# A change to a kernel

A Trainium2 kernel in raw Bass. Each change is traced through the code before it is run; then its result is given, and at the end why.

## The kernel

This version passes the check below.

~~~python
from contextlib import ExitStack
import concourse.bass as bass
from concourse import mybir
ALU = mybir.AluOpType
ACT = mybir.ActivationFunctionType
AX_X = mybir.AxisListType.X
F32 = mybir.dt.float32
I32 = mybir.dt.int32
U32 = mybir.dt.uint32
P = 128
BANK = 512
GF = 8
GS = GF // 2
T_RING = 3
SHARED_RING = 6
TURNED_RING = 8
BURST = 4
SUM_LAG = 5
LAST_SUM_LAG = 2
QUAD = 32
ORDER = ("first second",
         "turned0 cross0 turned0 cross0 first second",
         "turned0 cross1 turned0 turned1 cross0 turned1 turned0 turned1 first second",
         "turned0 cross1 turned2 turned0 cross1 turned2 cross0 turned1 turned2 turned0 cross1 turned2 first second")
PAUSE_AFTER = 4
EVAC_LEAD_0 = 2
EVAC_LEAD = 1
LAYER_LEAD = 1
DVE_SHARE = {"cross": 7, "first": 7, "second": 7}
LAST_SHARE = {30: 9, 31: 11}
K_LEAD = 3
TR_STEP = (-4, -2, 4, 15)
Z_STEP = 6
MLP_STEP = {("l1", 0): (1, 11), ("l1", 1): (1, 17), ("l1", 2): (1, 21), ("l1", 3): (2, 2),
            ("l2", 0): (2, 11), ("l2", 1): (2, 18), ("l3", 0): (2, 23)}
LAST_STEP = {("l1", 0): (1, 10), ("l1", 1): (1, 13), ("l1", 2): (1, 16), ("l1", 3): (1, 18),
             ("l2", 0): (1, 21), ("l2", 1): (1, 23), ("l3", 0): (1, 26)}
def plan(fields):
    slots = []
    for h in range(fields // GF):
        f = [GF * h + x for x in range(GF)]
        n = 0
        for word in ORDER[h].split():
            if word[:-1] in ("cross", "turned"):
                kind, g, a = word[:-1], int(word[-1]), n // h
                new, old = f[2 * a:2 * a + 2], [GF * g + x for x in range(GF)]
                n += 1
                if kind == "cross":
                    slots.append(((kind, g, h, a), [[(new[x], j) for j in old] for x in (0, 1)]))
                else:
                    slots.append(((kind, g, h, a), [[(i, j) for i in old[x::2] for j in new] for x in (0, 1)]))
            elif word == "first":
                slots.append(((word, h, h, GS - 1), [[(i, j) for i in (f[x], f[x + 2]) for j in f[4:8]] for x in (0, 1)]))
            else:
                slots.append(((word, h, h, GS - 1),
                              [[(f[i + 4 * k], f[j + 4 * k]) for k in (0, 1) for i, j in ((2, 1), (0, 2), (0, 3))],
                               [(f[i + 4 * k], f[j + 4 * k]) for k in (0, 1) for i, j in ((1, 0), (3, 1), (3, 2))]]))
    return slots
def bank_of(kind, x):
    return 1 - x if kind == "second" else x
def placed(kind, halves):
    return halves[1] + halves[0] if kind == "second" else halves[0] + halves[1]
def runs(pairs):
    out = []
    for m, (i, _) in enumerate(pairs):
        if out and out[-1][0] == i:
            out[-1][2] += 1
        else:
            out.append([i, m, 1])
    return out
def z_columns(slots):
    at, k, columns = 0, 0, []
    for (kind, *_), halves in slots:
        n = len(halves[0]) + len(halves[1])
        if kind == "turned":
            columns.append([2 * P + q % 2 * P + q // 2 * QUAD + 2 * k + j for q in range(n // 2) for j in (0, 1)])
            k += 1
        else:
            columns.append(list(range(at, at + n)))
            at += n
    return columns, list(range(at, 2 * P))
def dlrm_tower(nc, dense, ids, tables, W1, b1, W2, b2, W3, KT, out):
    B, DC = dense.shape
    NF = len(tables)
    D = tables[0].shape[1]
    H1, H2 = W2.shape
    TILES = B // P
    NP = NF * (NF - 1) // 2
    GROUPS = NF // GF
    KC = W1.shape[0] // P
    M1, M2 = H1 // P, H2 // P
    SLOTS = plan(NF)
    NS = len(SLOTS)
    SIZE = [len(halves[0]) + len(halves[1]) for _, halves in SLOTS]
    K_AT = [sum(SIZE[:s]) for s in range(NS)]
    UPRIGHT = [s for s in range(NS) if SLOTS[s][0][0] != "turned"]
    TURNED = [s for s in range(NS) if SLOTS[s][0][0] == "turned"]
    Z_COLUMNS, DENSE_AT = z_columns(SLOTS)
    ZB = KC - 2
    assert sum(SIZE) == NP and NP + DC == KC * P and KC == 4 and 2 * D == P and TILES % 2 == 0
    assert sorted(sum(Z_COLUMNS, DENSE_AT)) == list(range(KC * P))
    assert 2 * len(TURNED) == QUAD and len(TURNED) % BURST == 0 and len(UPRIGHT) % 2 == 0 and SHARED_RING % 2 == 0
    FIRST_BLOCK = 1 + max(n for n, s in enumerate(UPRIGHT) if Z_COLUMNS[s][0] < P)
    STEPS = TILES * NS
    first_right = [min(s for s, (k, _) in enumerate(SLOTS) if k[2] == g) for g in range(GROUPS)]
    first_own = [min(s for s, (k, _) in enumerate(SLOTS) if k[1] == k[2] == g) for g in range(GROUPS)]
    pairs = [{(min(x), max(x)) for half in halves for x in half} for _, halves in SLOTS]
    assert len(set().union(*pairs)) == NP
    last_right = [max(s for s, (k, _) in enumerate(SLOTS) if k[2] == g) for g in range(GROUPS)]
    MLPS = [(0,)] + [(2 * x - 1, 2 * x) for x in range(1, TILES // 2)] + [(TILES - 1,)]
    MLP_OF = {t: x for x, tiles in enumerate(MLPS) for t in tiles}
    REDUCES = [[tuple(UPRIGHT[n:n + 2]) for n in range(0, len(UPRIGHT), 2)] for t in range(TILES)]
    REDUCES[-1][-1:] = [(s,) for s in UPRIGHT[-2:]]
    def reduces_of(n):
        t, n = divmod(n, len(UPRIGHT))
        return sum(map(len, REDUCES[:t])) + sum(UPRIGHT.index(some[0]) < n for some in (REDUCES[t] if t < TILES else []))
    upright_at = {(t, s): len(UPRIGHT) * t + n for t in range(TILES) for n, s in enumerate(UPRIGHT)}
    turned_at = {(t, s): len(TURNED) * t + n for t in range(TILES) for n, s in enumerate(TURNED)}
    bursts = len(TURNED) // BURST
    burst_at = {NS * t + TURNED[BURST * n + BURST - 1] + (LAST_SUM_LAG if t == TILES - 1 else SUM_LAG): (t, n)
                for t in range(TILES) for n in range(bursts)}
    assert len(burst_at) == TILES * bursts
    evac_at = {NS * t + TURNED[-1] + SUM_LAG: t for t in range(TILES - 1)}
    STACKS = GROUPS * GS
    UNITS = [[range(0, GS), *(range(x, x + 1) for x in range(GS, STACKS))]]
    UNITS += [[range(GS * g, GS * g + GS) for g in range(GROUPS)]] * (TILES - 1)
    def unit_of(t, stack):
        return next(n for n, unit in enumerate(UNITS[t]) if stack in unit)
    turns = []
    for n, unit in enumerate(UNITS[0]):
        g, a = unit[0] // GS, unit[0] % GS
        turns.append((first_right[g] + g * a - 1, "tr", 0, n))
    for t in range(1, TILES):
        for g in range(GROUPS):
            turns.append((NS * t + TR_STEP[g], "tr", t, g))
    for t in range(TILES - 1):
        turns.append((NS * (t + 1) + Z_STEP, "z", t, 0))
    turns.sort(key=lambda x: x[0])
    turn_at = {use[1:]: n for n, use in enumerate(turns)}
    assert all(turn_at["z", t, 0] < turn_at["z", t + 1, 0] for t in range(TILES - 2))
    ring = []
    for at in range(-1, STEPS):
        if at >= 0:
            ring.append(at)
        ring += [-1 - n for n, use in enumerate(turns) if use[0] == at]
    place_in_ring = {x: n for n, x in enumerate(ring)}
    assert len(ring) == STEPS + len(turns) and ring[-3:] == [STEPS - 3, STEPS - 2, STEPS - 1]
    uses = []
    for x, tiles in enumerate(MLPS[:-1]):
        for (what, m), at in (LAST_STEP if tiles[-1] == TILES - 2 else MLP_STEP).items():
            uses.append((NS * (tiles[-1] + at[0]) + at[1], what, x, m))
    uses.sort(key=lambda x: x[0])
    ordinal = {use[1:]: n for n, use in enumerate(uses)}
    for x, tiles in enumerate(MLPS[:-1]):
        order = [ordinal["l1", x, m] for m in range(M1)] + [ordinal["l2", x, m] for m in range(M2)] + [ordinal["l3", x, 0]]
        assert order == sorted(order) and (x == 0 or ordinal["l2", x - 1, M2 - 1] < ordinal["l1", x, 0])
        assert uses[order[0]][0] > turns[turn_at["z", tiles[-1], 0]][0]
    turns_by, uses_by = {}, {}
    for n, (at, *use) in enumerate(turns):
        turns_by.setdefault(at, []).append((n, *use))
    for n, (at, *use) in enumerate(uses):
        uses_by.setdefault(at, []).append((n, *use))
    ctx = ExitStack()
    with ctx:
        def sb(name, shape, dt):
            return ctx.enter_context(nc.sbuf_tensor(name, shape, dt))
        def sem(name):
            return ctx.enter_context(nc.semaphore(name))
        kst = sb("kst", [P, NP * D // 2], F32)
        E = sb("E", [P, 2, NF, D], F32)
        eT = sb("eT", [P, 2, NF // 2, P], F32)
        prod = sb("prod", [P, SHARED_RING, 2 * BANK], F32)
        prod_t = sb("prod_t", [P, TURNED_RING, 2 * BANK], F32)
        z = sb("z", [P, 2, ZB * P], F32)
        zT = sb("zT", [P, 2, KC, 2 * P], F32)
        h1T = sb("h1T", [P, M1, 2 * P], F32)
        h2T = sb("h2T", [P, M2, 2 * P], F32)
        w1 = sb("w1", [P, KC, H1], F32)
        w2 = sb("w2", [P, M1, H2], F32)
        w3 = sb("w3", [P, M2], F32)
        b1c = sb("b1c", [P, M1], F32)
        b2c = sb("b2c", [P, M2], F32)
        ident = sb("ident", [P, P], F32)
        ones = sb("ones", [P, 2 * QUAD - 2], F32)
        idx = sb("idx", [P, TILES, NF], I32)
        y = sb("y", [1, 2, 2 * P], F32)
        pause = sb("pause", [P, BANK], F32)
        T = ctx.enter_context(nc.psum_tensor("T", [P, T_RING, 2 * BANK], F32))
        psE = ctx.enter_context(nc.psum_tensor("psE", [P, BANK], F32))
        psZ = ctx.enter_context(nc.psum_tensor("psZ", [P, BANK], F32))
        idx_first = sem("idx_first")
        idx_rest = sem("idx_rest")
        gathered_0 = [sem(f"gathered_0_{x}") for x in range(STACKS)]
        gathered = [[sem(f"gathered{u}_{g}") for g in range(GROUPS)] for u in range(2)]
        dense_in = [sem(f"dense_in{u}") for u in range(2)]
        weights_in = sem("weights_in")
        k_in = [sem(f"k_in{s}") for s in range(NS)]
        ident_0 = sem("ident_0")
        ident_1 = sem("ident_1")
        ones_0 = sem("ones_0")
        ones_1 = sem("ones_1")
        paused = sem("paused")
        turn_done = sem("turn_done")
        turn_out = sem("turn_out")
        layer_done = sem("layer_done")
        layer_out = sem("layer_out")
        t_ready = sem("t_ready")
        mult_done = sem("mult_done")
        dve_reduced = sem("dve_reduced")
        act_reduced = sem("act_reduced")
        summed = sem("summed")
        z_block_out = sem("z_block_out")
        tail_pe = sem("tail_pe")
        tail_act = sem("tail_act")
        tail_dve = sem("tail_dve")
        y_out = [sem(f"y_out{u}") for u in range(2)]
        def share(t, s):
            return LAST_SHARE.get(s, DVE_SHARE[SLOTS[s][0][0]]) if t == TILES - 1 else DVE_SHARE[SLOTS[s][0][0]]
        ends = [T[:, x % T_RING, BANK * y:BANK * y + P] for x in range(len(ring) - 3, len(ring)) for y in (0, 1)]
        Z_OUT, L1_OUT = (ends[0], ends[4]), (psE[:, 0:P], ends[1], ends[2], ends[3])
        L2_OUT, L3_OUT = (ends[5], psZ[:, 0:P]), ends[0]
        LAST_ZT = (len(MLPS) - 1) % 2
        def k_cols(s):
            return slice(K_AT[s] * D // 2, (K_AT[s] + SIZE[s]) * D // 2)
        def place(t, s):
            return prod[:, upright_at[t, s] % SHARED_RING, :]
        def place_turned(t, s):
            return prod_t[:, turned_at[t, s] % TURNED_RING, :]
        def s_ring(t, s):
            return place_in_ring[NS * t + s] % T_RING
        def halves_of(n, blocks):
            at = place_in_ring[-1 - n] % T_RING
            return T[:, at, :].rearrange("p (x c) -> p x c", x=2)[:, :, 0:blocks * D].rearrange("p x (k b) -> p k x b", b=D)
        block = ctx.enter_context(nc.Block())
        @block.sync
        def _(sp):
            def load_k(s):
                sp.dma_start(kst[:, k_cols(s)], KT[:, k_cols(s)]).then_inc(k_in[s], 16)
            def load_dense(t):
                to = z[:, t % 2, DENSE_AT[0]:DENSE_AT[0] + DC]
                sp.dma_start(to, dense[bass.ts(t, P), :]).then_inc(dense_in[t % 2], 16)
            def store_y(x):
                start, size = MLPS[x][0] * P, len(MLPS[x]) * P
                sp.dma_start(out[:, start:start + size], y[:, x % 2, 0:size]).then_inc(y_out[x % 2], 16)
            sp.dma_start(idx[:, 0, :], ids[0:P, :]).then_inc(idx_first, 16)
            for s in range(NS):
                stack = GS * SLOTS[s][0][2] + SLOTS[s][0][3] - K_LEAD
                if SLOTS[s][0][2] > 0 and (stack < 0 or SLOTS[s][0][2:] != SLOTS[s - 1][0][2:]):
                    sp.wait_ge(gathered_0[max(0, stack)], 16 * 2)
                load_k(s)
                if s == first_own[1]:
                    sp.dma_start(idx[:, 1:TILES, :], ids[P:B, :].rearrange("(t p) f -> p t f", p=P)).then_inc(idx_rest, 16)
            load_dense(0)
            load_dense(1)
            sp.wait_ge(gathered_0[STACKS - 1], 16 * 2)
            sp.dma_start(w1[:, :, :], W1.rearrange("(k p) m -> p k m", p=P)).then_inc(weights_in, 16)
            sp.dma_start(w2[:, :, :], W2.rearrange("(k p) m -> p k m", p=P)).then_inc(weights_in, 16)
            sp.dma_start(w3[:, :], W3).then_inc(weights_in, 16)
            sp.dma_start(b1c[:, :], b1).then_inc(weights_in, 16)
            sp.dma_start(b2c[:, :], b2).then_inc(weights_in, 16)
            for t in range(TILES):
                if t >= 1 and t + 1 < TILES:
                    sp.wait_ge(turn_done, turn_at["z", t - 1, 0] + 1)
                    load_dense(t + 1)
                for x, tiles in enumerate(MLPS[:-1]):
                    if NS * t <= uses[ordinal["l3", x, 0]][0] < NS * (t + 1):
                        sp.wait_ge(layer_out, ordinal["l3", x, 0] + 1)
                        store_y(x)
            sp.wait_ge(tail_act, 6)
            store_y(len(MLPS) - 1)
            for u in range(2):
                sp.wait_ge(y_out[u], 16 * len(MLPS[u::2]))
        @block.gpsimd
        def _(pool):
            def gather(t, f):
                u, g = t % 2, f // GF
                if t == 0 and f == 0:
                    pool.wait_ge(idx_first, 16)
                if t == 1 and f == 0:
                    pool.wait_ge(idx_rest, 16)
                if t >= 1 and NS * (t - 1) + f > 0:
                    pool.wait_ge(mult_done, NS * (t - 1) + f)
                nc.gpsimd.indirect_dma_start(
                    out=E[:, u, f, :], out_offset=None, in_=tables[f],
                    in_offset=bass.IndirectOffsetOnAxis(ap=idx[:, t, f:f + 1].bitcast(U32), axis=0),
                ).then_inc(gathered[u][g] if t else gathered_0[f // 2], 16)
            def keep_apart(n):
                if n > 0:
                    pool.wait_ge(paused, n)
                nc.gpsimd.memset(pause[:, :], 0.0).then_inc(paused, 1)
            nc.gpsimd.memset(ident[:, :], 0.0).then_inc(ident_0, 1)
            for f in range(GF):
                gather(0, f)
                if f % PAUSE_AFTER == PAUSE_AFTER - 1:
                    keep_apart(f // PAUSE_AFTER)
            pool.wait_ge(ident_0, 1)
            nc.gpsimd.affine_select(out=ident[:, :], in_=ident[:, :], compare_op=ALU.not_equal, fill=1.0,
                                    base=0, pattern=[[-1, P]], channel_multiplier=1).then_inc(ident_1, 1)
            for f in range(GF, NF):
                gather(0, f)
                if f % PAUSE_AFTER == PAUSE_AFTER - 1:
                    keep_apart(f // PAUSE_AFTER)
            for t in range(1, TILES):
                for f in range(NF):
                    gather(t, f)
        @block.scalar
        def _(act):
            def empty(n, what, t, m):
                act.wait_ge(turn_done, n + 1)
                if what == "tr":
                    unit = UNITS[t][m]
                    to = eT[:, t % 2, unit[0]:unit[-1] + 1, :]
                else:
                    at = MLPS[MLP_OF[t]].index(t) * P
                    to = zT[:, MLP_OF[t] % 2, 0:ZB, at:at + P]
                blocks = len(unit) if what == "tr" else ZB
                nc.scalar.activation(to.rearrange("p k (x b) -> p k x b", b=D), halves_of(n, blocks), ACT.Copy).then_inc(turn_out, 1)
            def evacuate(n, what, x, m):
                act.wait_ge(layer_done, n + 1)
                size = len(MLPS[x]) * P
                if what == "l1":
                    last = nc.scalar.activation(h1T[:, m, 0:size], psE[:, 0:size], ACT.Relu, bias=b1c[:, m:m + 1])
                elif what == "l2":
                    last = nc.scalar.activation(h2T[:, m, 0:size], psE[:, 0:size], ACT.Relu, bias=b2c[:, m:m + 1])
                else:
                    if x >= 2:
                        act.wait_ge(y_out[x % 2], 16 * (x // 2))
                    last = nc.scalar.activation(y[:, x % 2, 0:size], psE[0:1, 0:size], ACT.Copy)
                last.then_inc(layer_out, 1)
            def evacuate_block(t):
                at = MLPS[MLP_OF[t]].index(t) * P
                act.wait_ge(summed, bursts * (t + 1))
                nc.scalar.activation(zT[:, MLP_OF[t] % 2, ZB:KC, at:at + P], psZ[:, 0:2 * P].rearrange("p (k b) -> p k b", b=P), ACT.Copy).then_inc(z_block_out, 1)
            def reduce(t, s):
                act.wait_ge(mult_done, NS * t + s + 1)
                if s == UPRIGHT[0] and t >= 2:
                    act.wait_ge(turn_done, turn_at["z", t - 2, 0] + 1)
                for m in range(share(t, s), SIZE[s]):
                    x = place(t, s)[:, m * D:(m + 1) * D]
                    last = nc.scalar.activation(x, x, ACT.Copy, accum_out=z[:, t % 2, Z_COLUMNS[s][m]:Z_COLUMNS[s][m] + 1])
                last.then_inc(act_reduced, 1)
            empty_by, evacs_by = {}, {}
            for at, some in turns_by.items():
                empty_by.setdefault(max(-1, at - (EVAC_LEAD_0 if at < NS else EVAC_LEAD)), []).extend(some)
            for at, some in uses_by.items():
                evacs_by.setdefault(at - LAYER_LEAD, []).extend(some)
            first_layer = True
            for n, *use in empty_by.get(-1, []):
                empty(n, *use)
            for t in range(TILES):
                for s in range(NS):
                    if NS * t + s in evac_at:
                        evacuate_block(evac_at[NS * t + s])
                    for n, *use in empty_by.get(NS * t + s, []):
                        empty(n, *use)
                    for n, what, x, m in evacs_by.get(NS * t + s, []):
                        if what == "l1" and first_layer:
                            act.wait_ge(weights_in, 5 * 16)
                            first_layer = False
                        evacuate(n, what, x, m)
                    if (t, s) in upright_at:
                        reduce(t, s)
                    if (t, s) == (TILES - 1, NS - 3):
                        act.wait_ge(tail_pe, 1)
                        nc.scalar.activation(zT[:, LAST_ZT, 0, 0:P], Z_OUT[0], ACT.Copy).then_inc(tail_act, 1)
                        evacuate_block(TILES - 1)
            act.wait_ge(tail_pe, 2)
            nc.scalar.activation(zT[:, LAST_ZT, 1, 0:P], Z_OUT[1], ACT.Copy).then_inc(tail_act, 1)
            for m in (0, 2):
                act.wait_ge(tail_pe, 3 + m)
                nc.scalar.activation(h1T[:, m, 0:P], L1_OUT[m], ACT.Relu, bias=b1c[:, m:m + 1]).then_inc(tail_act, 1)
            act.wait_ge(tail_pe, 3 + M1)
            nc.scalar.activation(h2T[:, 0, 0:P], L2_OUT[0], ACT.Relu, bias=b2c[:, 0:1]).then_inc(tail_act, 1)
            act.wait_ge(tail_pe, 3 + M1 + M2)
            act.wait_ge(y_out[LAST_ZT], 16 * ((len(MLPS) - 1) // 2))
            nc.scalar.activation(y[:, LAST_ZT, 0:P], L3_OUT[0:1], ACT.Copy).then_inc(tail_act, 1)
        @block.vector
        def _(dve):
            def multiply(t, s):
                (kind, g, h, a), _ = SLOTS[s]
                u = t % 2
                dve.wait_ge(t_ready, NS * t + s + 1)
                if kind == "turned":
                    if t == 0 or s == first_right[h] or SLOTS[s - 1][0][0] != "turned":
                        dve.wait_ge(turn_out, turn_at["tr", t, unit_of(t, GS * h + a)] + 1)
                    n = turned_at[t, s] - TURNED_RING
                    if n >= 0:
                        dve.wait_ge(summed, n // BURST + 1)
                    j = (GF * h) // 2 + a
                    nc.vector.tensor_tensor(place_turned(t, s).rearrange("p (q b) -> p q b", b=P),
                                            T[:, s_ring(t, s), :].rearrange("p (q b) -> p q b", b=P),
                                            eT[:, u, j:j + 1, :].broadcast_to([P, 2 * GS, P]), ALU.mult).then_inc(mult_done, 1)
                    return
                if s == first_own[h]:
                    if t == 0:
                        for x in range(GS * h, GS * h + GS):
                            dve.wait_ge(gathered_0[x], 16 * 2)
                    else:
                        dve.wait_ge(gathered[u][h], 16 * GF * ((t + 1) // 2))
                before = upright_at[t, s] - SHARED_RING + 1
                if before > 0:
                    dve.wait_ge(act_reduced, before)
                    dve.wait_ge(dve_reduced, reduces_of(before))
                p = place(t, s)[:, 0:SIZE[s] * D].rearrange("p (x m h) -> p x m h", x=2, h=D)
                ts = T[:, s_ring(t, s), :].rearrange("p (x m h) -> p x m h", x=2, h=D)
                right = E[:, u, GF * g:GF * g + GF, :]
                if kind == "cross":
                    last = nc.vector.tensor_tensor(p, ts, right.unsqueeze(1).broadcast_to([P, 2, GF, D]), ALU.mult)
                elif kind == "first":
                    rights = right[:, 4:8, :].rearrange("p f h -> p (f h)").unsqueeze(1).broadcast_to([P, 4, 4 * D])
                    last = nc.vector.tensor_tensor(place(t, s).rearrange("p (k m) -> p k m", k=4),
                                                   T[:, s_ring(t, s), :].rearrange("p (k m) -> p k m", k=4), rights, ALU.mult)
                else:
                    rights = bass.AP(right.tensor, right.offset, [list(right.ap[0]), [D, 2], [4 * D, 2], [1, 3 * D]])
                    last = nc.vector.tensor_tensor(p.rearrange("p x (k m) h -> p x k (m h)", k=2),
                                                   ts[:, :, 0:6, :].rearrange("p x (k m) h -> p x k (m h)", k=2), rights, ALU.mult)
                last.then_inc(mult_done, 1)
            def reduce(t, some):
                k, at = share(t, some[0]), Z_COLUMNS[some[0]][0]
                by = Z_COLUMNS[some[-1]][0] - at if len(some) > 1 else P
                for n, s in enumerate(some):
                    assert share(t, s) == k and Z_COLUMNS[s][:k] == list(range(at + n * by, at + n * by + k))
                dve.wait_ge(mult_done, NS * t + some[-1] + 1)
                ring = upright_at[t, some[0]] % SHARED_RING
                p = prod[:, ring:ring + len(some), 0:k * D].rearrange("p x (n h) -> p x n h", h=D)
                to = z[:, t % 2, at:at + k]
                nc.vector.tensor_reduce(bass.AP(to.tensor, to.offset, [list(to.ap[0]), [by, len(some)], [1, k]]), p, AX_X, ALU.add).then_inc(dve_reduced, 1)
            nc.vector.memset(ones[:, :], 0.0).then_inc(ones_0, 1)
            dve.wait_ge(ones_0, 1)
            for x in (0, 1):
                nc.vector.memset(ones[x * D:x * D + D, QUAD - 2 + x:QUAD - 1 + x], 1.0).then_inc(ones_1, 1)
            for at in range(STEPS + 1):
                t, s = at // NS, at % NS
                if at < STEPS:
                    multiply(t, s)
                    if s == UPRIGHT[0] and t >= 2:
                        dve.wait_ge(turn_done, turn_at["z", t - 2, 0] + 1)
                t, s = (at - 1) // NS, (at - 1) % NS
                for some in REDUCES[t] if at >= 1 else []:
                    if some[-1] == s:
                        reduce(t, some)
            def relu(o, x, bias):
                nc.vector.tensor_scalar(o, x, bias, 0.0, ALU.add, ALU.max).then_inc(tail_dve, 1)
            for m in (1, 3):
                dve.wait_ge(tail_pe, 3 + m)
                relu(h1T[:, m, 0:P], L1_OUT[m], b1c[:, m:m + 1])
            dve.wait_ge(tail_pe, 4 + M1)
            relu(h2T[:, 1, 0:P], L2_OUT[1], b2c[:, 1:2])
        @block.tensor
        def _(pe):
            def free_place(at):
                if at >= T_RING:
                    x = ring[at - T_RING]
                    if x >= 0:
                        pe.wait_ge(mult_done, x + 1)
                    else:
                        pe.wait_ge(turn_out, -x)
            def transpose_rows(o, source):
                for x in (0, 1):
                    rows = slice(x * D, x * D + D)
                    last = nc.tensor.matmul(o[:, x, :], source[rows], ident[rows, rows], is_transpose=True, start=True, stop=True)
                return last
            def use_turn(n, what, t, m):
                at = place_in_ring[-1 - n]
                free_place(at)
                places = halves_of(n, GS)
                if what == "tr":
                    if t > 0:
                        pe.wait_ge(gathered[t % 2][m], 16 * GF * ((t + 1) // 2))
                    for k, x in enumerate(UNITS[t][m]):
                        if t == 0:
                            pe.wait_ge(gathered_0[x], 16 * 2)
                        last = transpose_rows(places[:, k, :, :], E[:, t % 2, 2 * x:2 * x + 2, :].rearrange("p f h -> p (f h)"))
                else:
                    pe.wait_ge(dve_reduced, reduces_of(len(UPRIGHT) * (t + 1)))
                    pe.wait_ge(act_reduced, len(UPRIGHT) * (t + 1))
                    pe.wait_ge(dense_in[t % 2], 16 * (t // 2 + 1))
                    for k in range(ZB):
                        last = transpose_rows(places[:, k, :, :], z[:, t % 2, k * P:(k + 1) * P])
                last.then_inc(turn_done, 1)
            def layer(o, w, src, blocks, part):
                for k in range(blocks)[part]:
                    last = nc.tensor.matmul(o, w(k), src[:, k, :], start=(k == 0), stop=(k == blocks - 1))
                return last
            def dense_layer(what, x, m, size, o, part=slice(None)):
                if what == "l1":
                    return layer(o, lambda k: w1[:, k, m * P:(m + 1) * P], zT[:, x % 2, :, 0:size], KC, part)
                if what == "l2":
                    return layer(o, lambda k: w2[:, k, m * P:(m + 1) * P], h1T[:, :, 0:size], M1, part)
                return layer(o[0:1], lambda k: w3[:, k:k + 1], h2T[:, :, 0:size], M2, part)
            def wait_inputs(what, x, m):
                if what == "l1" and m == 0:
                    if x == 0:
                        pe.wait_ge(weights_in, 5 * 16)
                    pe.wait_ge(z_block_out, MLPS[x][-1] + 1)
            def use_bank(n, what, x, m):
                if n > 0:
                    pe.wait_ge(layer_out, n)
                if what == "l1" and m == 0:
                    pe.wait_ge(turn_out, turn_at["z", MLPS[x][-1], 0] + 1)
                wait_inputs(what, x, m)
                size = len(MLPS[x]) * P
                dense_layer(what, x, m, size, psE[:, 0:size]).then_inc(layer_done, 1)
            def products(t, s):
                (kind, g, h, a), halves = SLOTS[s]
                if t == 0:
                    pe.wait_ge(k_in[s], 16)
                if t == 0 or s == first_right[h]:
                    pe.wait_ge(turn_out, turn_at["tr", t, unit_of(t, GS * h + a)] + 1)
                free_place(place_in_ring[NS * t + s])
                at = K_AT[s] * D // 2
                if kind == "turned":
                    for m in range(GS):
                        for x in (0, 1):
                            rows = slice(x * D, x * D + D)
                            last = nc.tensor.matmul(T[:, s_ring(t, s), x * BANK + m * P:x * BANK + (m + 1) * P],
                                                    kst[rows, at + m * P:at + (m + 1) * P], eT[rows, t % 2, GS * g + m, :],
                                                    start=True, stop=True)
                    last.then_inc(t_ready, 1)
                    return
                parts = [runs(half) for half in halves]
                order = [(x, *part) for both in zip(*parts) for x, part in enumerate(both)]
                order += [(x, *part) for x in (0, 1) for part in parts[x][min(map(len, parts)):]]
                for x, i, m, w in order:
                    rows = slice(x * D, x * D + D)
                    assert i % 2 == x
                    bank = bank_of(kind, x) * BANK
                    last = nc.tensor.matmul(T[:, s_ring(t, s), bank + m * D:bank + (m + w) * D],
                                            eT[rows, t % 2, i // 2, :], kst[rows, at + m * D:at + (m + w) * D], start=True, stop=True)
                last.then_inc(t_ready, 1)
            def sum_burst(t, n):
                pe.wait_ge(mult_done, NS * t + TURNED[BURST * n + BURST - 1] + 1)
                if n == 0 and t == 0:
                    pe.wait_ge(ones_1, 2)
                if n == 0 and t > 0:
                    pe.wait_ge(z_block_out, t)
                for k in range(BURST * n, BURST * n + BURST):
                    p = place_turned(t, TURNED[k])
                    for c in range(P // QUAD):
                        last = nc.tensor.matmul(psZ[c * QUAD:(c + 1) * QUAD, 0:2 * P], ones[:, QUAD - 2 - 2 * k:2 * QUAD - 2 - 2 * k],
                                                p[:, 2 * c * P:(2 * c + 2) * P], start=(k == 0), stop=(k == len(TURNED) - 1))
                last.then_inc(summed, 1)
            pe.wait_ge(ident_1, 1)
            for n, *use in turns_by.get(-1, []):
                use_turn(n, *use)
            for at in range(STEPS):
                products(at // NS, at % NS)
                for n, *use in turns_by.get(at, []):
                    use_turn(n, *use)
                for n, *use in uses_by.get(at, []):
                    use_bank(n, *use)
                if at in burst_at and at < STEPS - 1:
                    sum_burst(*burst_at[at])
            def transpose_last(k, slots):
                pe.wait_ge(dve_reduced, reduces_of(len(UPRIGHT) * (TILES - 1) + slots))
                pe.wait_ge(act_reduced, len(UPRIGHT) * (TILES - 1) + slots)
                nc.tensor.transpose(Z_OUT[k], z[:, (TILES - 1) % 2, k * P:(k + 1) * P], ident[:, :]).then_inc(tail_pe, 1)
            def last_l1(m, k):
                return nc.tensor.matmul(L1_OUT[m], w1[:, k, m * P:(m + 1) * P], zT[:, LAST_ZT, k, 0:P], start=(k == 2), stop=(k == 1))
            pe.wait_ge(mult_done, STEPS - 2)
            transpose_last(0, FIRST_BLOCK)
            for at in range(STEPS - 1, STEPS + LAST_SUM_LAG):
                if at in burst_at:
                    sum_burst(*burst_at[at])
            pe.wait_ge(layer_out, len(uses))
            pe.wait_ge(z_block_out, TILES)
            pe.wait_ge(dense_in[(TILES - 1) % 2], 16 * ((TILES - 1) // 2 + 1))
            for m in range(M1):
                if m == 2:
                    pe.wait_ge(mult_done, STEPS - 1)
                for k in (2, 3):
                    last_l1(m, k)
            pe.wait_ge(tail_act, 1)
            for m in range(M1):
                last_l1(m, 0)
            pe.wait_ge(mult_done, STEPS)
            transpose_last(1, len(UPRIGHT))
            pe.wait_ge(tail_act, 2)
            for m in range(M1):
                last_l1(m, 1).then_inc(tail_pe, 1)
            for k in range(M1):
                if k % 2:
                    pe.wait_ge(tail_dve, k // 2 + 1)
                else:
                    pe.wait_ge(tail_act, 3 + k // 2)
                for m in range(M2):
                    last = nc.tensor.matmul(L2_OUT[m], w2[:, k, m * P:(m + 1) * P], h1T[:, k, 0:P], start=(k == 0), stop=(k == M1 - 1))
                    if k == M1 - 1:
                        last.then_inc(tail_pe, 1)
            for k in range(M2):
                if k:
                    pe.wait_ge(tail_dve, 3)
                else:
                    pe.wait_ge(tail_act, 5)
                last = nc.tensor.matmul(L3_OUT[0:1], w3[:, k:k + 1], h2T[:, k, 0:P], start=(k == 0), stop=(k == M2 - 1))
            last.then_inc(tail_pe, 1)
def kernel(**inputs):
    import numpy as np
    import concourse.bacc as bacc
    from concourse.bass_utils import run_bass_kernel_spmd
    nc = bacc.Bacc("TRN2", target_bir_lowering=False, num_devices=1)
    arrays = {}
    def given(name, a):
        a = np.ascontiguousarray(a)
        arrays[name] = a
        return nc.dram_tensor(name, a.shape, mybir.dt.from_np(a.dtype), kind="ExternalInput").ap()
    fields = inputs["ids"].shape[1]
    args = [given(n, inputs[n]) for n in ("dense_ctx", "ids")]
    args.append([given(f"tbl_{f}", inputs[f"tbl_{f}"]) for f in range(fields)])
    def number(i, j):
        i, j = min(i, j), max(i, j)
        return i * (fields - 1) - i * (i - 1) // 2 + j - i - 1
    slots = plan(fields)
    W1 = np.asarray(inputs["W_top1"])
    pairs = W1.shape[0] - inputs["dense_ctx"].shape[1]
    columns, dense_at = z_columns(slots)
    W1z = np.empty_like(W1)
    for s, ((kind, *_), halves) in enumerate(slots):
        W1z[columns[s]] = W1[[number(i, j) for i, j in placed(kind, halves)]]
    W1z[dense_at] = W1[pairs:]
    args += [given("W_top1", W1z), given("b_top1", np.asarray(inputs["b_top1"]).reshape(-1, P).T),
             given("W_top2", inputs["W_top2"]), given("b_top2", np.asarray(inputs["b_top2"]).reshape(-1, P).T),
             given("W_top3", np.asarray(inputs["W_top3"]).reshape(-1, P).T)]
    k = np.asarray(inputs["L0_rec_kernel"])
    rows = [np.concatenate([k[:, number(i, j), :].T if i < j else k[:, number(i, j), :]
                            for _, halves in slots for i, j in halves[x]], axis=1) for x in (0, 1)]
    args.append(given("K_T", np.concatenate(rows, axis=0)))
    batch = inputs["ids"].shape[0]
    out = nc.dram_tensor("y_out_dram", (1, batch), F32, kind="ExternalOutput").ap()
    dlrm_tower(nc, *args, out)
    r = run_bass_kernel_spmd(nc, [arrays], core_ids=[0])
    return r.results[0]["y_out_dram"].reshape(batch, 1)
~~~

## The check

Each version is built for the chip and then run in the instruction-level simulator with its race detector on. The run must end, and the outputs must be finite and agree with the reference within bounds. A version can fail by a data race, a semaphore race, a deadlock, NaN or inf, wrong values, a read of memory that it has not written, or a refusal by the build. The simulator fills memory that was never written with NaN and refuses most reads of bytes that still belong to an earlier tile.

## Change 1, to the kernel above

~~~diff
--- before.py
+++ after.py
@@ -25,7 +25,6 @@
 PAUSE_AFTER = 4
 EVAC_LEAD_0 = 2
 EVAC_LEAD = 1
-LAYER_LEAD = 1
 DVE_SHARE = {"cross": 7, "first": 7, "second": 7}
 LAST_SHARE = {30: 9, 31: 11}
 K_LEAD = 3
@@ -135,9 +134,20 @@
             turns.append((NS * t + TR_STEP[g], "tr", t, g))
     for t in range(TILES - 1):
         turns.append((NS * (t + 1) + Z_STEP, "z", t, 0))
+    for x, tiles in enumerate(MLPS[:-1]):
+        for (what, m), at in (LAST_STEP if tiles[-1] == TILES - 2 else MLP_STEP).items():
+            turns.append((NS * (tiles[-1] + at[0]) + at[1], what, x, m))
     turns.sort(key=lambda x: x[0])
     turn_at = {use[1:]: n for n, use in enumerate(turns)}
-    assert all(turn_at["z", t, 0] < turn_at["z", t + 1, 0] for t in range(TILES - 2))
+    for x, tiles in enumerate(MLPS[:-1]):
+        order = [turn_at["z", t, 0] for t in tiles] + [turn_at["l1", x, m] for m in range(M1)]
+        order += [turn_at["l2", x, m] for m in range(M2)] + [turn_at["l3", x, 0]]
+        assert order == sorted(order) and (x == 0 or turn_at["l2", x - 1, M2 - 1] < turn_at["l1", x, 0])
+    layers = [n for n, (_, what, *_) in enumerate(turns) if what not in ("tr", "z")]
+    assert all(later[0] > turns[n][0] for n in layers for later in turns[n + 1:n + 2])
+    turns_by = {}
+    for n, (at, *use) in enumerate(turns):
+        turns_by.setdefault(at, []).append((n, *use))
     ring = []
     for at in range(-1, STEPS):
         if at >= 0:
@@ -145,21 +155,6 @@
         ring += [-1 - n for n, use in enumerate(turns) if use[0] == at]
     place_in_ring = {x: n for n, x in enumerate(ring)}
     assert len(ring) == STEPS + len(turns) and ring[-3:] == [STEPS - 3, STEPS - 2, STEPS - 1]
-    uses = []
-    for x, tiles in enumerate(MLPS[:-1]):
-        for (what, m), at in (LAST_STEP if tiles[-1] == TILES - 2 else MLP_STEP).items():
-            uses.append((NS * (tiles[-1] + at[0]) + at[1], what, x, m))
-    uses.sort(key=lambda x: x[0])
-    ordinal = {use[1:]: n for n, use in enumerate(uses)}
-    for x, tiles in enumerate(MLPS[:-1]):
-        order = [ordinal["l1", x, m] for m in range(M1)] + [ordinal["l2", x, m] for m in range(M2)] + [ordinal["l3", x, 0]]
-        assert order == sorted(order) and (x == 0 or ordinal["l2", x - 1, M2 - 1] < ordinal["l1", x, 0])
-        assert uses[order[0]][0] > turns[turn_at["z", tiles[-1], 0]][0]
-    turns_by, uses_by = {}, {}
-    for n, (at, *use) in enumerate(turns):
-        turns_by.setdefault(at, []).append((n, *use))
-    for n, (at, *use) in enumerate(uses):
-        uses_by.setdefault(at, []).append((n, *use))
     ctx = ExitStack()
     with ctx:
         def sb(name, shape, dt):
@@ -186,8 +181,7 @@
         y = sb("y", [1, 2, 2 * P], F32)
         pause = sb("pause", [P, BANK], F32)
         T = ctx.enter_context(nc.psum_tensor("T", [P, T_RING, 2 * BANK], F32))
-        psE = ctx.enter_context(nc.psum_tensor("psE", [P, BANK], F32))
-        psZ = ctx.enter_context(nc.psum_tensor("psZ", [P, BANK], F32))
+        psZ = ctx.enter_context(nc.psum_tensor("psZ", [P, 2, BANK], F32))
         idx_first = sem("idx_first")
         idx_rest = sem("idx_rest")
         gathered_0 = [sem(f"gathered_0_{x}") for x in range(STACKS)]
@@ -202,8 +196,7 @@
         paused = sem("paused")
         turn_done = sem("turn_done")
         turn_out = sem("turn_out")
-        layer_done = sem("layer_done")
-        layer_out = sem("layer_out")
+        half_done = sem("half_done")
         t_ready = sem("t_ready")
         mult_done = sem("mult_done")
         dve_reduced = sem("dve_reduced")
@@ -217,8 +210,8 @@
         def share(t, s):
             return LAST_SHARE.get(s, DVE_SHARE[SLOTS[s][0][0]]) if t == TILES - 1 else DVE_SHARE[SLOTS[s][0][0]]
         ends = [T[:, x % T_RING, BANK * y:BANK * y + P] for x in range(len(ring) - 3, len(ring)) for y in (0, 1)]
-        Z_OUT, L1_OUT = (ends[0], ends[4]), (psE[:, 0:P], ends[1], ends[2], ends[3])
-        L2_OUT, L3_OUT = (ends[5], psZ[:, 0:P]), ends[0]
+        Z_OUT, L1_OUT = (ends[0], ends[4]), (psZ[:, TILES % 2, 0:P], ends[1], ends[2], ends[3])
+        L2_OUT, L3_OUT = (ends[5], psZ[:, (TILES - 1) % 2, 0:P]), ends[0]
         LAST_ZT = (len(MLPS) - 1) % 2
         def k_cols(s):
             return slice(K_AT[s] * D // 2, (K_AT[s] + SIZE[s]) * D // 2)
@@ -228,9 +221,8 @@
             return prod_t[:, turned_at[t, s] % TURNED_RING, :]
         def s_ring(t, s):
             return place_in_ring[NS * t + s] % T_RING
-        def halves_of(n, blocks):
-            at = place_in_ring[-1 - n] % T_RING
-            return T[:, at, :].rearrange("p (x c) -> p x c", x=2)[:, :, 0:blocks * D].rearrange("p x (k b) -> p k x b", b=D)
+        def two_banks(n):
+            return T[:, place_in_ring[-1 - n] % T_RING, :].rearrange("p (x c) -> p x c", x=2)
         block = ctx.enter_context(nc.Block())
         @block.sync
         def _(sp):
@@ -263,8 +255,8 @@
                     sp.wait_ge(turn_done, turn_at["z", t - 1, 0] + 1)
                     load_dense(t + 1)
                 for x, tiles in enumerate(MLPS[:-1]):
-                    if NS * t <= uses[ordinal["l3", x, 0]][0] < NS * (t + 1):
-                        sp.wait_ge(layer_out, ordinal["l3", x, 0] + 1)
+                    if NS * t <= turns[turn_at["l3", x, 0]][0] < NS * (t + 1):
+                        sp.wait_ge(turn_out, turn_at["l3", x, 0] + 1)
                         store_y(x)
             sp.wait_ge(tail_act, 6)
             store_y(len(MLPS) - 1)
@@ -307,30 +299,33 @@
         def _(act):
             def empty(n, what, t, m):
                 act.wait_ge(turn_done, n + 1)
-                if what == "tr":
-                    unit = UNITS[t][m]
-                    to = eT[:, t % 2, unit[0]:unit[-1] + 1, :]
+                if what in ("tr", "z"):
+                    if what == "tr":
+                        unit = UNITS[t][m]
+                        blocks, to = len(unit), eT[:, t % 2, unit[0]:unit[-1] + 1, :]
+                    else:
+                        at = MLPS[MLP_OF[t]].index(t) * P
+                        blocks, to = ZB, zT[:, MLP_OF[t] % 2, 0:ZB, at:at + P]
+                    last = nc.scalar.activation(to.rearrange("p k (x b) -> p x k b", b=D),
+                                                two_banks(n)[:, :, 0:blocks * D].rearrange("p x (k b) -> p x k b", b=D), ACT.Copy)
                 else:
-                    at = MLPS[MLP_OF[t]].index(t) * P
-                    to = zT[:, MLP_OF[t] % 2, 0:ZB, at:at + P]
-                blocks = len(unit) if what == "tr" else ZB
-                nc.scalar.activation(to.rearrange("p k (x b) -> p k x b", b=D), halves_of(n, blocks), ACT.Copy).then_inc(turn_out, 1)
-            def evacuate(n, what, x, m):
-                act.wait_ge(layer_done, n + 1)
-                size = len(MLPS[x]) * P
-                if what == "l1":
-                    last = nc.scalar.activation(h1T[:, m, 0:size], psE[:, 0:size], ACT.Relu, bias=b1c[:, m:m + 1])
-                elif what == "l2":
-                    last = nc.scalar.activation(h2T[:, m, 0:size], psE[:, 0:size], ACT.Relu, bias=b2c[:, m:m + 1])
-                else:
-                    if x >= 2:
-                        act.wait_ge(y_out[x % 2], 16 * (x // 2))
-                    last = nc.scalar.activation(y[:, x % 2, 0:size], psE[0:1, 0:size], ACT.Copy)
-                last.then_inc(layer_out, 1)
+                    x, size = t, len(MLPS[t]) * P
+                    source = two_banks(n)[:, :, 0:size // 2]
+                    def halves(o):
+                        return o.rearrange("p (x b) -> p x b", x=2)
+                    if what == "l1":
+                        last = nc.scalar.activation(halves(h1T[:, m, 0:size]), source, ACT.Relu, bias=b1c[:, m:m + 1])
+                    elif what == "l2":
+                        last = nc.scalar.activation(halves(h2T[:, m, 0:size]), source, ACT.Relu, bias=b2c[:, m:m + 1])
+                    else:
+                        if x >= 2:
+                            act.wait_ge(y_out[x % 2], 16 * (x // 2))
+                        last = nc.scalar.activation(halves(y[:, x % 2, 0:size]), source[0:1], ACT.Copy)
+                last.then_inc(turn_out, 1)
             def evacuate_block(t):
                 at = MLPS[MLP_OF[t]].index(t) * P
                 act.wait_ge(summed, bursts * (t + 1))
-                nc.scalar.activation(zT[:, MLP_OF[t] % 2, ZB:KC, at:at + P], psZ[:, 0:2 * P].rearrange("p (k b) -> p k b", b=P), ACT.Copy).then_inc(z_block_out, 1)
+                nc.scalar.activation(zT[:, MLP_OF[t] % 2, ZB:KC, at:at + P], psZ[:, t % 2, 0:2 * P].rearrange("p (k b) -> p k b", b=P), ACT.Copy).then_inc(z_block_out, 1)
             def reduce(t, s):
                 act.wait_ge(mult_done, NS * t + s + 1)
                 if s == UPRIGHT[0] and t >= 2:
@@ -339,11 +334,9 @@
                     x = place(t, s)[:, m * D:(m + 1) * D]
                     last = nc.scalar.activation(x, x, ACT.Copy, accum_out=z[:, t % 2, Z_COLUMNS[s][m]:Z_COLUMNS[s][m] + 1])
                 last.then_inc(act_reduced, 1)
-            empty_by, evacs_by = {}, {}
+            empty_by = {}
             for at, some in turns_by.items():
                 empty_by.setdefault(max(-1, at - (EVAC_LEAD_0 if at < NS else EVAC_LEAD)), []).extend(some)
-            for at, some in uses_by.items():
-                evacs_by.setdefault(at - LAYER_LEAD, []).extend(some)
             first_layer = True
             for n, *use in empty_by.get(-1, []):
                 empty(n, *use)
@@ -351,13 +344,11 @@
                 for s in range(NS):
                     if NS * t + s in evac_at:
                         evacuate_block(evac_at[NS * t + s])
-                    for n, *use in empty_by.get(NS * t + s, []):
-                        empty(n, *use)
-                    for n, what, x, m in evacs_by.get(NS * t + s, []):
+                    for n, what, x, m in empty_by.get(NS * t + s, []):
                         if what == "l1" and first_layer:
                             act.wait_ge(weights_in, 5 * 16)
                             first_layer = False
-                        evacuate(n, what, x, m)
+                        empty(n, what, x, m)
                     if (t, s) in upright_at:
                         reduce(t, s)
                     if (t, s) == (TILES - 1, NS - 3):
@@ -463,44 +454,50 @@
             def use_turn(n, what, t, m):
                 at = place_in_ring[-1 - n]
                 free_place(at)
-                places = halves_of(n, GS)
+                banks = two_banks(n)
                 if what == "tr":
                     if t > 0:
                         pe.wait_ge(gathered[t % 2][m], 16 * GF * ((t + 1) // 2))
                     for k, x in enumerate(UNITS[t][m]):
                         if t == 0:
                             pe.wait_ge(gathered_0[x], 16 * 2)
-                        last = transpose_rows(places[:, k, :, :], E[:, t % 2, 2 * x:2 * x + 2, :].rearrange("p f h -> p (f h)"))
-                else:
+                        last = transpose_rows(banks[:, :, k * D:(k + 1) * D], E[:, t % 2, 2 * x:2 * x + 2, :].rearrange("p f h -> p (f h)"))
+                elif what == "z":
                     pe.wait_ge(dve_reduced, reduces_of(len(UPRIGHT) * (t + 1)))
                     pe.wait_ge(act_reduced, len(UPRIGHT) * (t + 1))
                     pe.wait_ge(dense_in[t % 2], 16 * (t // 2 + 1))
                     for k in range(ZB):
-                        last = transpose_rows(places[:, k, :, :], z[:, t % 2, k * P:(k + 1) * P])
+                        last = transpose_rows(banks[:, :, k * D:(k + 1) * D], z[:, t % 2, k * P:(k + 1) * P])
+                else:
+                    wait_inputs(what, t, m)
+                    dense_half(n, what, t, m, 0).then_inc(half_done, 1)
+                    return
                 last.then_inc(turn_done, 1)
-            def layer(o, w, src, blocks, part):
-                for k in range(blocks)[part]:
-                    last = nc.tensor.matmul(o, w(k), src[:, k, :], start=(k == 0), stop=(k == blocks - 1))
+            def change_over(n, what, x, m):
+                pe.wait_ge(half_done, layers.index(n) + 1)
+                dense_half(n, what, x, m, 1).then_inc(turn_done, 1)
+            def layer(part, banks, half, w, source, blocks):
+                for k in range(blocks):
+                    for x in (0, 1):
+                        rows, to = slice(x * D, x * D + D), x ^ part
+                        last = nc.tensor.matmul(banks[:, to, 0:half], w(k)[rows], source(k)[rows, to * half:(to + 1) * half],
+                                                start=(part == 0 and k == 0), stop=(part == 1 and k == blocks - 1))
                 return last
-            def dense_layer(what, x, m, size, o, part=slice(None)):
+            def dense_half(n, what, x, m, part):
+                banks, half = two_banks(n), len(MLPS[x]) * P // 2
                 if what == "l1":
-                    return layer(o, lambda k: w1[:, k, m * P:(m + 1) * P], zT[:, x % 2, :, 0:size], KC, part)
+                    return layer(part, banks, half, lambda k: w1[:, k, m * P:(m + 1) * P], lambda k: zT[:, x % 2, k, :], KC)
                 if what == "l2":
-                    return layer(o, lambda k: w2[:, k, m * P:(m + 1) * P], h1T[:, :, 0:size], M1, part)
-                return layer(o[0:1], lambda k: w3[:, k:k + 1], h2T[:, :, 0:size], M2, part)
+                    return layer(part, banks, half, lambda k: w2[:, k, m * P:(m + 1) * P], lambda k: h1T[:, k, :], M1)
+                return layer(part, banks[0:1], half, lambda k: w3[:, k:k + 1], lambda k: h2T[:, k, :], M2)
             def wait_inputs(what, x, m):
                 if what == "l1" and m == 0:
                     if x == 0:
                         pe.wait_ge(weights_in, 5 * 16)
                     pe.wait_ge(z_block_out, MLPS[x][-1] + 1)
-            def use_bank(n, what, x, m):
-                if n > 0:
-                    pe.wait_ge(layer_out, n)
-                if what == "l1" and m == 0:
                     pe.wait_ge(turn_out, turn_at["z", MLPS[x][-1], 0] + 1)
-                wait_inputs(what, x, m)
-                size = len(MLPS[x]) * P
-                dense_layer(what, x, m, size, psE[:, 0:size]).then_inc(layer_done, 1)
+                elif m == 0:
+                    pe.wait_ge(turn_out, turn_at[("l1", x, M1 - 1) if what == "l2" else ("l2", x, M2 - 1)] + 1)
             def products(t, s):
                 (kind, g, h, a), halves = SLOTS[s]
                 if t == 0:
@@ -532,12 +529,12 @@
                 pe.wait_ge(mult_done, NS * t + TURNED[BURST * n + BURST - 1] + 1)
                 if n == 0 and t == 0:
                     pe.wait_ge(ones_1, 2)
-                if n == 0 and t > 0:
-                    pe.wait_ge(z_block_out, t)
+                if n == 0 and t > 1:
+                    pe.wait_ge(z_block_out, t - 1)
                 for k in range(BURST * n, BURST * n + BURST):
                     p = place_turned(t, TURNED[k])
                     for c in range(P // QUAD):
-                        last = nc.tensor.matmul(psZ[c * QUAD:(c + 1) * QUAD, 0:2 * P], ones[:, QUAD - 2 - 2 * k:2 * QUAD - 2 - 2 * k],
+                        last = nc.tensor.matmul(psZ[c * QUAD:(c + 1) * QUAD, t % 2, 0:2 * P], ones[:, QUAD - 2 - 2 * k:2 * QUAD - 2 - 2 * k],
                                                 p[:, 2 * c * P:(2 * c + 2) * P], start=(k == 0), stop=(k == len(TURNED) - 1))
                 last.then_inc(summed, 1)
             pe.wait_ge(ident_1, 1)
@@ -545,10 +542,11 @@
                 use_turn(n, *use)
             for at in range(STEPS):
                 products(at // NS, at % NS)
+                for n, what, *use in turns_by.get(at - 1, []):
+                    if n in layers:
+                        change_over(n, what, *use)
                 for n, *use in turns_by.get(at, []):
                     use_turn(n, *use)
-                for n, *use in uses_by.get(at, []):
-                    use_bank(n, *use)
                 if at in burst_at and at < STEPS - 1:
                     sum_burst(*burst_at[at])
             def transpose_last(k, slots):
@@ -562,7 +560,7 @@
             for at in range(STEPS - 1, STEPS + LAST_SUM_LAG):
                 if at in burst_at:
                     sum_burst(*burst_at[at])
-            pe.wait_ge(layer_out, len(uses))
+            pe.wait_ge(turn_out, len(turns))
             pe.wait_ge(z_block_out, TILES)
             pe.wait_ge(dense_in[(TILES - 1) % 2], 16 * ((TILES - 1) // 2 + 1))
             for m in range(M1):
~~~

### Trace

1. The hunks in order.
- `LAYER_LEAD` is removed.
- Layer uses (l1, l2, l3) join `turns`; new asserts; `layers` and `turns_by` are built; `uses` is removed. `ring` now holds layer entries.
- `psE` is removed; `psZ` becomes `[P, 2, BANK]`.
- `layer_done` and `layer_out` are replaced by `half_done`.
- Tail: `L1_OUT[0]` is `psZ[:, TILES % 2]`, `L2_OUT[1]` is `psZ[:, (TILES-1) % 2]`.
- `halves_of` becomes `two_banks`.
- SP stores wait on `turn_out`.
- ACT `empty` also evacuates layers; `evacuate_block` reads `psZ[:, t % 2]`.
- PE: layers in two parts on row tiles, `change_over`, `wait_inputs`.
- `sum_burst` writes `psZ[:, t % 2]`, waits `z_block_out >= t - 1`.
- The tail waits `turn_out >= len(turns)`.

2. Sizes. `LAST_SHARE` keys 30, 31 fit four groups: 2 + 6 + 10 + 14 = 32 slots, NF = 32, NP = 496, DC = 16, D = 64, ZB = 2. Turned slots: 2 + 6 + 8 = 16, matching `2 * len(TURNED) == QUAD`. TURNED = 2, 4, 8, 10, 11, 13, 14, 15, 18, 20, 21, 23, 25, 26, 27, 29. PSUM: T is 6 banks, psZ 2 banks, 8 in all. TILES is not printed; the step keys fix M1 = 4, M2 = 2.

3. Asserts. Steps modulo 32 for t ≥ 1: tr at 28, 30, 4, 15; z at 6; layers at 11, 17, 21, 2, 11, 18, 23 (MLP_STEP). Groups end at tiles 0, 2, 4, so group 0 sits at 43, 49, 53, 66, 75, 82, 87 and group 1 starts at 64 + 43 = 107. No layer shares a step with a turn. LAST_STEP gives 10, 13, 16, 18, 21, 23, 26 in the last tile, where the tr turns are at 4 and 15 and z at 6. The previous group ends at tile TILES-4, its l3 at offset 23 of tile TILES-2. The strict assert holds. `ring[-3:]` holds, since the last turn is at offset 26 of the last tile.

4. Order of `turn_done`. A layer at step a increments it in `change_over` after `products(a+1)`, before the turns of step a+1. LAST l1 at 16 follows tr at 15; l1 at 13 changes over at 14, before tr at 15. Counts stay in index order; the Trainium skill page "TensorE: Matmul & The Clock Gate" states that matmuls complete in program order.

5. Deadlock on the ring? Where no other turn stands at a-1, a+1 or a+2, the ring reads a, L, a+1, a+2, a+3. L waits on entry a-2 (`mult_done >= a-1`, or a turn). In that case `products(a+1)` waits on a-1, `products(a+2)` on a, `products(a+3)` on `turn_out` of L. `change_over` comes after `products(a+1)`, so both parts of L are issued before any later ring entry on PE waits on it. With tr at 15 and L at 16 of the last tile: ring 15, tr, 16, L, 17, 18, then the layer turn at 18; L waits on multiply 15, `products(17)` waits on `turn_out` of tr, `products(18)` on 16, the layer turn at 18 on L.

6. ACT side. `empty(L)` is placed at ACT step a-1, before `reduce(a-1)`, and waits for PE to pass `products(a+1)` and the change-over. Does PE need anything ACT does later? `products(a+1)` needs `mult_done >= a`. Multiply a-1 needs `act_reduced >= upright_at - 5`, that is reduces six upright slots back, issued on ACT before step a-1. It also may need `summed >= n // BURST + 1` with n eight turned slots back; bursts lie at 10+5 = 15, 20, 28, 34. Example a = 53 (offset 21): multiply 20 has turned index 9, n = 1, needs burst 0 at 15, done. a = 43 (offset 11): multiply 10, index 3, n = -5 in the previous tile, index 11, burst 2 at 28. Those are met earlier on PE.

7. `sum_burst` waits. Only `mult_done` and `z_block_out >= t-1`; evacuation of tile t-2 is at ACT step 32(t-1)+2. Bank `t % 2` was last read by `evacuate_block(t-2)`, count t-1: correct. `evacuate_block(t)` at ACT step 32t+34 waits on the burst at PE step 32t+34. At step 66, L = l1,3 is at 66 too: ACT empties it at step 65, waiting for PE `products(67)`, change-over; the burst at 66 precedes that and needs `mult_done` of slot 29 only. Then ACT step 66 evacuates. No cycle.

8. `wait_inputs`. l1,0 at 43 waits `z_block_out >= 1` (ACT step 34) and `turn_out` of z at 38. l2,0 waits for l1,3's evacuation; ACT counts in order, so all h1T blocks are covered. l2,1 follows on PE. l3 waits for l2,1. Turn tr at 47 is emptied at ACT 46, layer 49 at 48: order by index kept. In tile 0, lead 2 applies below 32; tr(1,0) at 28, tr(1,1) at 30, monotone.

9. Write after read on h1T. ACT writes `h1T[m]` of group x+1 after `turn_done` of a later turn than l2 of group x, which PE incremented after those matmuls. h2T likewise. zT[x % 2] is rewritten by z of group x+2's first tile; for x = 1 (l1 at 107–130, done 131), tile 5's z at 198 and block at 194 after `summed`, a later PE increment. For x = 0 (l1 to 67), tile 3's block at 130. Ordered.

10. Accumulation. Part 0: row tile 0 into bank 0, row tile 1 into bank 1, `start` at k = 0 in each bank. Columns: bank `to` gets batch columns `to*half`. Part 1 swaps: rows 64–127 add into bank 0, rows 0–63 into bank 1, with `start` false. Each bank sums both row halves over all k. The Trainium skill page "PSUM — Partial Sum Buffer" warns that different row tiles must not write one bank at once; `pe.wait_ge(half_done, layers.index(n) + 1)` separates the parts. `products(a+1)` between them writes another ring slot, so no bits are cleared. For l3, output is partition 0 only, one quadrant, cleared and set the same way. For size 128, half = 64, `source(k)` columns 0:128 were written. ACT's `halves` matches bank to column half.

11. Row-tile hand-over between ring users. A new user of a slot waits on `mult_done` or `turn_out`, both after the earlier PE writes completed. Transposes: `banks[:, :, kD:(k+1)D]` indexed `[:, x, :]` equals the old layout; the ACT copy uses `p x k b` on both sides.

12. SP. The store of x is emitted in tile t where l3's step lies, after `turn_done` of z(t-1) at 32t+6; l3 at 32t+23. The next `load_dense` is needed at 32(t+2)+6. No cycle. `turn_out` of l3 covers the y write.

13. Tail. `L1_OUT[0]` bank `TILES % 2` was read by `evacuate_block(TILES-2)`; `z_block_out >= TILES` covers it and also the other bank for `L2_OUT[1]`. `ends` slots: the last three ring entries are products; ends[0], ends[1] wait `mult_done >= STEPS-2`, ends[2], ends[3] `STEPS-1`, ends[4] `STEPS`. `turn_out >= len(turns)` covers h1T, h2T reads: the last l3 at offset 26 changes over at 27, emptied at ACT step 25, before the tail at step 29. It waits `y_out` for x-2, stored earlier by SP.

14. Weighing. No race, cycle, broken assert or wrong sum was found. The riskiest new access is part 1's row-swapped accumulation into the banks of part 0, closed by `pe.wait_ge(half_done, layers.index(n) + 1)`. The forecast is a pass.

Verdict before the run: it passes the check (chance of passing: 80 in 100).

### Result

The version passed the check.

## Why change 1 passed

A near version failed with a data race:

~~~text
PsumBankConflict: PSUM bank conflict (core 0): PE WRITE(T) and the earlier PE WRITE(T) both use PSUM bank 2, partitions 0-31, and nothing orders them: the earlier instruction is PE instruction #393 and engine PE is only synchronized with PE instructions through #370. PSUM collision: two Tensor Engine matmuls from different row tiles (stationary operands at SBUF partitions 0 and 64, tiling mode 64x128) write the same PSUM bank quadrant (partitions 0-127 and 0-127) without ordering. The PE array runs different row tiles of one tiling mode concurrently; on trn2 this is NRT error 1004 (PSUM_COLLISION) at 4 or more fp32 columns per matmul and silently wrong sums at 1-2 columns.
[cut]
~~~

From that version to this one:

~~~diff
--- before.py
+++ after.py
@@ -144,4 +144,6 @@
         order += [turn_at["l2", x, m] for m in range(M2)] + [turn_at["l3", x, 0]]
         assert order == sorted(order) and (x == 0 or turn_at["l2", x - 1, M2 - 1] < turn_at["l1", x, 0])
+    layers = [n for n, (_, what, *_) in enumerate(turns) if what not in ("tr", "z")]
+    assert all(later[0] > turns[n][0] for n in layers for later in turns[n + 1:n + 2])
     turns_by = {}
     for n, (at, *use) in enumerate(turns):
@@ -195,4 +197,5 @@
         turn_done = sem("turn_done")
         turn_out = sem("turn_out")
+        half_done = sem("half_done")
         t_ready = sem("t_ready")
         mult_done = sem("mult_done")
@@ -468,20 +471,24 @@
                 else:
                     wait_inputs(what, t, m)
-                    last = dense_layer(what, t, m, len(MLPS[t]) * P // 2, banks)
+                    dense_half(n, what, t, m, 0).then_inc(half_done, 1)
+                    return
                 last.then_inc(turn_done, 1)
-            def layer(banks, half, w, source, blocks):
-                for order in (((0, 0), (1, 1)), ((1, 0), (0, 1))):
-                    for k in range(blocks):
-                        for x, to in order:
-                            rows = slice(x * D, x * D + D)
-                            last = nc.tensor.matmul(banks[:, to, 0:half], w(k)[rows], source(k)[rows, to * half:(to + 1) * half],
-                                                    start=(x == to and k == 0), stop=(x != to and k == blocks - 1))
+            def change_over(n, what, x, m):
+                pe.wait_ge(half_done, layers.index(n) + 1)
+                dense_half(n, what, x, m, 1).then_inc(turn_done, 1)
+            def layer(part, banks, half, w, source, blocks):
+                for k in range(blocks):
+                    for x in (0, 1):
+                        rows, to = slice(x * D, x * D + D), x ^ part
+                        last = nc.tensor.matmul(banks[:, to, 0:half], w(k)[rows], source(k)[rows, to * half:(to + 1) * half],
+                                                start=(part == 0 and k == 0), stop=(part == 1 and k == blocks - 1))
                 return last
-            def dense_layer(what, x, m, half, banks):
+            def dense_half(n, what, x, m, part):
+                banks, half = two_banks(n), len(MLPS[x]) * P // 2
                 if what == "l1":
-                    return layer(banks, half, lambda k: w1[:, k, m * P:(m + 1) * P], lambda k: zT[:, x % 2, k, :], KC)
+                    return layer(part, banks, half, lambda k: w1[:, k, m * P:(m + 1) * P], lambda k: zT[:, x % 2, k, :], KC)
                 if what == "l2":
-                    return layer(banks, half, lambda k: w2[:, k, m * P:(m + 1) * P], lambda k: h1T[:, k, :], M1)
-                return layer(banks[0:1], half, lambda k: w3[:, k:k + 1], lambda k: h2T[:, k, :], M2)
+                    return layer(part, banks, half, lambda k: w2[:, k, m * P:(m + 1) * P], lambda k: h1T[:, k, :], M1)
+                return layer(part, banks[0:1], half, lambda k: w3[:, k:k + 1], lambda k: h2T[:, k, :], M2)
             def wait_inputs(what, x, m):
                 if what == "l1" and m == 0:
@@ -536,4 +543,7 @@
             for at in range(STEPS):
                 products(at // NS, at % NS)
+                for n, what, *use in turns_by.get(at - 1, []):
+                    if n in layers:
+                        change_over(n, what, *use)
                 for n, *use in turns_by.get(at, []):
                     use_turn(n, *use)
~~~

The weakest place is `layer`. It splits the contraction into row tiles at partitions 0 and 64, and both tiles must add into each of the two banks of a `T` slot.

The rule is in the message and in the Trainium skill page "PSUM — Partial Sum Buffer": matmuls from different row tiles of one tiling mode must not write one bank quadrant unordered, and queue order on PE does not separate them.

The near version issued `((0, 0), (1, 1))` and then `((1, 0), (0, 1))` with no wait between. The numbers in the message fit the first layer turn, l1,0 at step 43. It has ring place 61, so slot 1 of `T`. Counting PE matmuls from 1, 386 precede it, so #393 is its last matmul with `x == 0, to == 0`, and the later write to that bank is the first with `x == 1, to == 0`.

The passing version gives each row tile its own bank within a part (`to = x ^ part`). Part 0 ends in `.then_inc(half_done, 1)`, and `change_over` holds part 1 with `pe.wait_ge(half_done, layers.index(n) + 1)`. `start=(part == 0 and k == 0)` clears the written-bits of each bank once, so part 1 accumulates.

`change_over` is issued one step later, ahead of that step's turns, and the assert on `later[0] > turns[n][0]` keeps `turn_done` in index order. On a chip this version is not run.

The trace in hindsight. Step 10 decided it: it named the row-swapped accumulation and the `half_done` wait, the place where the near version failed.

Step 7 is false in "Only `mult_done` and `z_block_out >= t-1`": the first burst of tile 0 also waits `ones_1 >= 2`.

Step 12 is false in "needed at 32(t+2)+6": the load after the store is `load_dense(t + 2)`, needed by the z turn at 32(t+3)+6. Step 12 also does not hold for the group under `LAST_STEP`: its l3 lies at offset 26, and SP's iteration `t = TILES - 1` has no `turn_done` wait. None of these errors changes a finding.

Steps 2, 3 and 9 rested on sizes inferred from constants, with TILES unprinted. The result settles the asserts and the deadlock questions of steps 5 to 7 for these inputs in the simulator.

To carry over. When a change splits a matmul's contraction over row tiles that accumulate into the same PSUM bank, list which row tile writes which bank in issue order, and check that a completion semaphore wait or an explicit drain stands at every change of row tile, within one tiling mode, on a bank quadrant. Check also that, within such an accumulation group, `start` is set only on the first write to each bank quadrant.
